# Low part of the shared layer and the base-plus-graph add moved from the Pool engine to the Vector engine in the steady turns, with the Pool's waits and gathers reordered

A Trainium2 kernel in raw Bass, reviewed for correctness before it was run.

## The reference

~~~python
import numpy as np
import jax
import jax.numpy as jnp
def _softmax(x, axis=-1):
    return jax.nn.softmax(x, axis=axis)
def _gelu(x):
    return jax.nn.gelu(x, approximate=True)
def _silu(x):
    return jax.nn.silu(x)
def _sigmoid(x):
    return jax.nn.sigmoid(x)
def _layernorm(x, axis=-1, eps=1e-05):
    m = jnp.mean(x, axis=axis, keepdims=True)
    v = jnp.var(x, axis=axis, keepdims=True)
    return (x - m) / jnp.sqrt(v + eps)
def _scatter_add(tgt, idx, src, axis=0):
    return tgt.at[idx].add(src)
def _segment_sum(src, seg, n):
    return jax.ops.segment_sum(src, seg, n)
kernel_name = 'mk_gps_d1_gnn_r8_305a37'
def setup_inputs(seed: int=0):
    np.random.seed(seed)
    _w = jnp.asarray
    def _rec_inputs():
        import jax
        import jax.numpy as jnp
        _gk = jax.random.key(seed)
        x = -0.0003713 + 1 * jax.random.normal(jax.random.fold_in(_gk, 1), (12500, 256), jnp.float32)
        src = jax.random.randint(jax.random.fold_in(_gk, 2), (200000,), 0, 12500, jnp.int32)
        dst = jnp.minimum((12500 * jax.random.uniform(jax.random.fold_in(_gk, 3), (200000,)) ** 2.0).astype(jnp.int32), 99999)
        _o = jnp.argsort(dst, stable=True)
        src = src[_o]
        dst = dst[_o]
        return (x, src, dst)
    x, src, dst = _rec_inputs()
    def _L0_gnn_setup():
        import jax, jax.numpy as jnp
        import numpy as np
        N, IN_CH, HEADS, OUT_CH, E = (6250, 256, 4, 64, 100000)
        key = jax.random.key(seed)
        k1, k2, k3, k4, k5 = jax.random.split(key, 5)
        x = jax.random.normal(k1, (N, IN_CH), dtype=jnp.float32)
        edge_index = jax.random.randint(k2, (2, E), 0, N, dtype=jnp.int64)
        bw = float(np.sqrt(6.0 / (IN_CH + HEADS * OUT_CH)))
        ba = float(np.sqrt(6.0 / (HEADS + OUT_CH)))
        weight = jax.random.uniform(k3, (IN_CH, HEADS * OUT_CH), jnp.float32, -bw, bw)
        attn_l = jax.random.uniform(k4, (HEADS, OUT_CH), jnp.float32, -ba, ba)
        attn_r = jax.random.uniform(k5, (HEADS, OUT_CH), jnp.float32, -ba, ba)
        return {'x': x, 'edge_index': edge_index, 'weight': weight, 'attn_l': attn_l, 'attn_r': attn_r}
    _L0_gnn_all = _L0_gnn_setup()
    _L0_gnn_in = {k: v for k, v in _L0_gnn_all.items() if k in ('weight', 'attn_l', 'attn_r')}
    del _L0_gnn_all
    def _L0_mix_setup():
        import jax, jax.numpy as jnp
        import numpy as np
        NHEAD = 8
        ATT_EPS = 1e-06
        LN_EPS = 1e-05
        def _layernorm(x, g, b):
            mu = jnp.mean(x, axis=-1, keepdims=True)
            var = jnp.mean(jnp.square(x - mu), axis=-1, keepdims=True)
            return (x - mu) * jax.lax.rsqrt(var + LN_EPS) * g + b
        key = jax.random.key(seed)
        ks = jax.random.split(key, 7)
        N, L, C = (4, 2048, 256)
        s = 1.0 / np.sqrt(C)
        return {'x': jax.random.normal(ks[0], (N, L, C), jnp.float32), 'Wq': jax.random.normal(ks[1], (C, C), jnp.float32) * s, 'Wk': jax.random.normal(ks[2], (C, C), jnp.float32) * s, 'Wv': jax.random.normal(ks[3], (C, C), jnp.float32) * s, 'Wm': jax.random.normal(ks[4], (C, C), jnp.float32) * s, 'W1': jax.random.normal(ks[5], (2 * C, 2 * C), jnp.float32) * (1.0 / np.sqrt(2 * C)), 'W2': jax.random.normal(ks[6], (2 * C, C), jnp.float32) * (1.0 / np.sqrt(2 * C)), 'g1': jnp.ones((C,), jnp.float32), 'b1': jnp.zeros((C,), jnp.float32), 'g2': jnp.ones((C,), jnp.float32), 'b2': jnp.zeros((C,), jnp.float32)}
    _L0_mix_all = _L0_mix_setup()
    _L0_mix_in = {k: v for k, v in _L0_mix_all.items() if k in ('Wq', 'Wk', 'Wv', 'Wm', 'W1', 'W2', 'g1', 'b1', 'g2', 'b2')}
    del _L0_mix_all
    def _L0_ffn_setup():
        import jax, jax.numpy as jnp
        import numpy as np
        B, A = (512, 8)
        IN, OUT = (256, 256)
        SH1, SH2 = (256, 128)
        EH1, EH2 = (128, 64)
        E, TOPK = (4, 2)
        def _shared_mlp(x, W1, b1, W2, b2, W3, b3):
            h = jax.nn.relu(x @ W1 + b1)
            h = jax.nn.relu(h @ W2 + b2)
            return h @ W3 + b3
        def _experts_mlp(x, eW1, eb1, eW2, eb2, eW3, eb3):
            h = jax.nn.relu(jnp.einsum('baf,efh->ebah', x, eW1) + eb1[:, None, None, :])
            h = jax.nn.relu(jnp.einsum('ebah,ehg->ebag', h, eW2) + eb2[:, None, None, :])
            o = jnp.einsum('ebag,ego->ebao', h, eW3) + eb3[:, None, None, :]
            return jnp.moveaxis(o, 0, -1)
        key = jax.random.key(seed)
        ks = jax.random.split(key, 16)
        s = 0.05
        return {'x': jax.random.normal(ks[0], (B, A, IN), jnp.float32), 'sW1': jax.random.normal(ks[1], (IN, SH1), jnp.float32) * s, 'sb1': jnp.zeros((SH1,), jnp.float32), 'sW2': jax.random.normal(ks[2], (SH1, SH2), jnp.float32) * s, 'sb2': jnp.zeros((SH2,), jnp.float32), 'sW3': jax.random.normal(ks[3], (SH2, OUT), jnp.float32) * s, 'sb3': jnp.zeros((OUT,), jnp.float32), 'eW1': jax.random.normal(ks[4], (E, IN, EH1), jnp.float32) * s, 'eb1': jnp.zeros((E, EH1), jnp.float32), 'eW2': jax.random.normal(ks[5], (E, EH1, EH2), jnp.float32) * s, 'eb2': jnp.zeros((E, EH2), jnp.float32), 'eW3': jax.random.normal(ks[6], (E, EH2, OUT), jnp.float32) * s, 'eb3': jnp.zeros((E, OUT), jnp.float32), 'gW': jax.random.normal(ks[7], (IN, E), jnp.float32) * s, 'gb': jnp.zeros((E,), jnp.float32)}
    _L0_ffn_all = _L0_ffn_setup()
    _L0_ffn_in = {k: v for k, v in _L0_ffn_all.items() if k in ('sW1', 'sb1', 'sW2', 'sb2', 'sW3', 'sb3', 'eW1', 'eb1', 'eW2', 'eb2', 'eW3', 'eb3', 'gW', 'gb')}
    del _L0_ffn_all
    return {'x': x, 'src': src, 'dst': dst, 'L0_gnn_weight': _L0_gnn_in['weight'], 'L0_gnn_attn_l': _L0_gnn_in['attn_l'], 'L0_gnn_attn_r': _L0_gnn_in['attn_r'], 'L0_mix_Wq': _L0_mix_in['Wq'], 'L0_mix_Wk': _L0_mix_in['Wk'], 'L0_mix_Wv': _L0_mix_in['Wv'], 'L0_mix_Wm': _L0_mix_in['Wm'], 'L0_mix_W1': _L0_mix_in['W1'], 'L0_mix_W2': _L0_mix_in['W2'], 'L0_mix_g1': _L0_mix_in['g1'], 'L0_mix_b1': _L0_mix_in['b1'], 'L0_mix_g2': _L0_mix_in['g2'], 'L0_mix_b2': _L0_mix_in['b2'], 'L0_ffn_sW1': _L0_ffn_in['sW1'], 'L0_ffn_sb1': _L0_ffn_in['sb1'], 'L0_ffn_sW2': _L0_ffn_in['sW2'], 'L0_ffn_sb2': _L0_ffn_in['sb2'], 'L0_ffn_sW3': _L0_ffn_in['sW3'], 'L0_ffn_sb3': _L0_ffn_in['sb3'], 'L0_ffn_eW1': _L0_ffn_in['eW1'], 'L0_ffn_eb1': _L0_ffn_in['eb1'], 'L0_ffn_eW2': _L0_ffn_in['eW2'], 'L0_ffn_eb2': _L0_ffn_in['eb2'], 'L0_ffn_eW3': _L0_ffn_in['eW3'], 'L0_ffn_eb3': _L0_ffn_in['eb3'], 'L0_ffn_gW': _L0_ffn_in['gW'], 'L0_ffn_gb': _L0_ffn_in['gb']}
def reference(x, src, dst, L0_gnn_weight, L0_gnn_attn_l, L0_gnn_attn_r, L0_mix_Wq, L0_mix_Wk, L0_mix_Wv, L0_mix_Wm, L0_mix_W1, L0_mix_W2, L0_mix_g1, L0_mix_b1, L0_mix_g2, L0_mix_b2, L0_ffn_sW1, L0_ffn_sb1, L0_ffn_sW2, L0_ffn_sb2, L0_ffn_sW3, L0_ffn_sb3, L0_ffn_eW1, L0_ffn_eb1, L0_ffn_eW2, L0_ffn_eb2, L0_ffn_eW3, L0_ffn_eb3, L0_ffn_gW, L0_ffn_gb):
    import jax
    import jax.numpy as jnp
    def _L0_gnn_ref(x, edge_index, weight, attn_l, attn_r):
        import jax, jax.numpy as jnp
        import numpy as np
        N, IN_CH, HEADS, OUT_CH, E = (6250, 256, 4, 64, 100000)
        heads, out_ch = attn_l.shape
        n = x.shape[0]
        xt = jnp.matmul(x, weight).reshape(-1, heads, out_ch)
        row, col = (edge_index[0], edge_index[1])
        alpha_l = jnp.einsum('ehd,hd->eh', xt[row], attn_l)
        alpha_r = jnp.einsum('ehd,hd->eh', xt[col], attn_r)
        alpha = jax.nn.softmax(jax.nn.leaky_relu(alpha_l + alpha_r, 0.01), axis=1)
        tmp = jnp.einsum('nh,nhd->nd', alpha[:n], xt[col[:n]])
        out = jnp.broadcast_to(tmp[:, None, :], (n, heads, out_ch))
        return out.reshape(n, heads * out_ch)
    def _L0_mix_ref(x, Wq, Wk, Wv, Wm, W1, W2, g1, b1, g2, b2):
        import jax, jax.numpy as jnp
        import numpy as np
        NHEAD = 8
        ATT_EPS = 1e-06
        LN_EPS = 1e-05
        def _layernorm(x, g, b):
            mu = jnp.mean(x, axis=-1, keepdims=True)
            var = jnp.mean(jnp.square(x - mu), axis=-1, keepdims=True)
            return (x - mu) * jax.lax.rsqrt(var + LN_EPS) * g + b
        N, L, C = x.shape
        H = NHEAD
        D = C // H
        q = (x @ Wq).reshape(N, L, H, D)
        k = (x @ Wk).reshape(N, L, H, D)
        v = (x @ Wv).reshape(N, L, H, D)
        Q = jax.nn.elu(q) + 1.0
        K = jax.nn.elu(k) + 1.0
        v = v / L
        KV = jnp.einsum('nshd,nshv->nhdv', K, v)
        Z = 1.0 / (jnp.einsum('nlhd,nhd->nlh', Q, K.sum(axis=1)) + ATT_EPS)
        msg = jnp.einsum('nlhd,nhdv,nlh->nlhv', Q, KV, Z) * L
        msg = msg.reshape(N, L, C) @ Wm
        msg = _layernorm(msg, g1, b1)
        h = jnp.concatenate([x, msg], axis=-1) @ W1
        h = jax.nn.relu(h) @ W2
        msg = _layernorm(h, g2, b2)
        return x + msg
    def _L0_ffn_ref(x, sW1, sb1, sW2, sb2, sW3, sb3, eW1, eb1, eW2, eb2, eW3, eb3, gW, gb):
        import jax, jax.numpy as jnp
        import numpy as np
        B, A = (512, 8)
        IN, OUT = (256, 256)
        SH1, SH2 = (256, 128)
        EH1, EH2 = (128, 64)
        E, TOPK = (4, 2)
        def _shared_mlp(x, W1, b1, W2, b2, W3, b3):
            h = jax.nn.relu(x @ W1 + b1)
            h = jax.nn.relu(h @ W2 + b2)
            return h @ W3 + b3
        def _experts_mlp(x, eW1, eb1, eW2, eb2, eW3, eb3):
            h = jax.nn.relu(jnp.einsum('baf,efh->ebah', x, eW1) + eb1[:, None, None, :])
            h = jax.nn.relu(jnp.einsum('ebah,ehg->ebag', h, eW2) + eb2[:, None, None, :])
            o = jnp.einsum('ebag,ego->ebao', h, eW3) + eb3[:, None, None, :]
            return jnp.moveaxis(o, 0, -1)
        all_out = _experts_mlp(x, eW1, eb1, eW2, eb2, eW3, eb3)
        shared = _shared_mlp(x, sW1, sb1, sW2, sb2, sW3, sb3)
        gates = jax.nn.softmax(x @ gW + gb, axis=-1)
        topv, topi = jax.lax.top_k(gates, TOPK)
        topw = jax.nn.softmax(topv, axis=-1)
        sel = jnp.take_along_axis(all_out, topi[:, :, None, :], axis=-1)
        gated = jnp.sum(sel * topw[:, :, None, :], axis=-1)
        return shared + gated
    edge_index = jnp.stack([src, dst])
    xn = _layernorm(x, axis=-1)
    x = x + _L0_gnn_ref(xn, edge_index, L0_gnn_weight, L0_gnn_attn_l, L0_gnn_attn_r) + _L0_mix_ref(xn[None], L0_mix_Wq, L0_mix_Wk, L0_mix_Wv, L0_mix_Wm, L0_mix_W1, L0_mix_W2, L0_mix_g1, L0_mix_b1, L0_mix_g2, L0_mix_b2)[0]
    x = x + _L0_ffn_ref(_layernorm(x, axis=-1)[None], L0_ffn_sW1, L0_ffn_sb1, L0_ffn_sW2, L0_ffn_sb2, L0_ffn_sW3, L0_ffn_sb3, L0_ffn_eW1, L0_ffn_eb1, L0_ffn_eW2, L0_ffn_eb2, L0_ffn_eW3, L0_ffn_eb3, L0_ffn_gW, L0_ffn_gb)[0]
    return x
_drawn_inputs = setup_inputs
def setup_inputs(seed=0):
    import zlib
    import numpy as np
    out = dict(_drawn_inputs(seed))
    spreads = {'L0_mix_g1': (1.0, 0.2),
     'L0_mix_b1': (0.0, 0.1),
     'L0_mix_g2': (1.0, 0.2),
     'L0_mix_b2': (0.0, 0.1),
     'L0_ffn_sb1': (0.0, 0.8),
     'L0_ffn_sb2': (0.0, 0.445),
     'L0_ffn_sb3': (0.0, 0.1),
     'L0_ffn_eb1': (0.0, 0.8),
     'L0_ffn_eb2': (0.0, 0.8),
     'L0_ffn_eb3': (0.0, 0.286),
     'L0_ffn_gb': (0.0, 0.8)}
    factors = {'L0_ffn_eW1': 3.066, 'L0_ffn_eW2': 2.679}
    for name, (base, spread) in spreads.items():
        noise = np.random.default_rng([zlib.crc32(name.encode()), seed]).standard_normal(out[name].shape)
        drawn = base * np.exp(spread * noise) if base else spread * noise
        out[name] = jnp.asarray(drawn.astype(out[name].dtype))
    for name, factor in factors.items():
        out[name] = (out[name] * factor).astype(out[name].dtype)
    return out
~~~

## The kernel before

This version passed the check below.

Parts that the change does not touch are left out, as marked.

~~~python
import math
from contextlib import ExitStack
import concourse.bass as bass
from concourse import mybir
F32 = mybir.dt.float32
F32R = mybir.dt.float32r
I32 = mybir.dt.int32
ALU = mybir.AluOpType
ACT = mybir.ActivationFunctionType
AXX = mybir.AxisListType.X
N_NODES = 12500
C = 256
HEADS, HEAD_CH = 4, 64
MIX_HEADS, MIX_CH = 8, 32
EXPERTS, TOPK = 4, 2
LN_EPS, ATT_EPS = 1e-5, 1e-6
P = 128
R = 128
T = 4
GR = R * T
NG = -(-N_NODES // GR)
LAST_T = 2
LAST_R = (N_NODES - (NG - 1) * GR) // LAST_T
LAST_AT = (NG - 1) * GR
CK = C // P
BANK = 512
LINE, HALF_LINE = 64, 32
MOVING, HELD = 0, 1
XT_W = C + HEADS
XA_W = XT_W + HEADS
KX_W = C + 2
XA_PITCH = KX_PITCH = 288
QUAD = 32
PARTS = (0, 8, 16)
# ... lines 35 to 37 left out
W_AT, W_TOTAL = {}, 0
# ... lines 39 to 42 left out
SEMAPHORES = (
# ... lines 44 to 53 left out
FIRST_LOADS, LATER_LOADS = 3, 27
def gps_layer(nc, A):
    ctx = ExitStack()
    with ctx:
        used = [0]
        def sb(name, shape, dt=F32, stack=ctx, side=None):
            lines = -(-4 * math.prod(shape[1:]) // LINE)
            if side is not None and used[0] % 2 != side:
                stack.enter_context(nc.sbuf_tensor(name + "_side", [P, LINE // 4], F32))
                used[0] += 1
            made = stack.enter_context(nc.sbuf_tensor(name, shape, dt))
            if -(-4 * math.prod(shape[1:]) // HALF_LINE) % 2:
                stack.enter_context(nc.sbuf_tensor(name + "_fill", [P, HALF_LINE // 4], F32))
            used[0] += lines
            return made
        S = {name: ctx.enter_context(nc.semaphore("s_" + name)) for name in SEMAPHORES}
# ... lines 70 to 79 left out
        table_xt = nc.dram_tensor("table_xt", [N_NODES, XT_W], F32)
        table_al = nc.dram_tensor("table_al", [N_NODES, HEADS], F32)
# ... lines 82 to 87 left out
        xT_hi_rows = nc.dram_tensor("xT_hi_table", [NG, P, CK * GR], F32).ap()
        xT_lo_rows = nc.dram_tensor("xT_lo_table", [NG, P, CK * GR], F32).ap()
        rn_rows = nc.dram_tensor("rn_table", [NG, R, 2 * T], F32).ap()
# ... lines 91 to 125 left out
        LX, LM, LY, LZ = (0, 4), 1, 2, 3
# ... lines 127 to 209 left out
        psum = ctx.enter_context(nc.psum_tensor("psum", [P, 8, BANK], F32))
# ... lines 211 to 228 left out
        def steps(eng, step, first, last):
# ... lines 230 to 233 left out
            for i in range(first + 2 * turns, last):
                step(i, i % 2)
        def dma16(v, par):
            return 16 * (v // 2 + 1) if isinstance(v, int) else 8 * (v - par) + 16
        def in_two(dma, out, in_, sem, rows=R):
# ... lines 239 to 241 left out
        def load_idx(sp, v, par):
            n, t = nodes(v), tiles(v)
            for k, of in enumerate((src_rows, dst_rows)):
                sp.dma_start(idx[par][0:n, k, 0:t], group_of(of, v)).then_inc(S[f"idx{par}"], 16)
        def wr(name, chunks):
            at, cols = W_AT[name]
# ... lines 248 to 260 left out
        def _(sp):
# ... lines 262 to 328 left out
            def phase1(v, par):
# ... lines 330 to 336 left out
                if isinstance(v, int) and v == NG - 3:
                    sp.wait_ge(S["xo0"], 4 * dma16(NG - 3, 0))
                    load_xT(0, 0)
                    load_rn(0, 0)
                if isinstance(v, int) and v == NG - 2:
                    sp.wait_ge(S["xo1"], 4 * dma16(NG - 2, 1))
                    load_rn(1, 1)
                if not isinstance(v, int) or v + 1 < NG:
# ... lines 345 to 353 left out
            sp.wait_ge(S["tab1"], 64 * (NG // 2))
            sp.wait_ge(S["xo0"], 4 * dma16(NG - 1, 0))
            sp.wait_ge(S["xo1"], 4 * dma16(NG - 2, 1))
            sp.wait_ge(S["hb_mm"], 1)
            sp.nop().then_inc(S["tables"], 1)
            load_xT(1, 1)
            leave_phase1(sp)
            sp.dma_start(gb_bc[:], A["L0_ffn_gb"].partition_broadcast(R)).then_inc(S["gw"], 16)
            def phase2(i, par, a=True, c=True, more=True, next_xT=True):
                if next_xT:
                    sp.wait_ge(S["xT_free"], i)
                    load_xT(i + 1, 1 - par)
                if a and more:
                    sp.wait_ge(S[f"gath{par}"], 8 * dma16(i, par))
                    load_idx(sp, i + 2, par)
                if c:
# ... lines 370 to 372 left out
                if a and more:
                    sp.wait_ge(S["t"], i + 1)
                    load_x(i + 2, par, "y")
                    load_rn(i + 2, par)
            sp.wait_ge(S["gath0"], 8 * dma16(0, 0))
            load_idx(sp, 2, 0)
            sp.wait_ge(S["xT_free"], 1)
            load_xT(2, 0)
            sp.wait_ge(S["gath1"], 8 * dma16(1, 1))
            load_idx(sp, 3, 1)
            for i in range(2):
# ... lines 384 to 398 left out
        def _(pe):
# ... lines 400 to 432 left out
            def p1_kx(v, par, pair, first=False, last=False):
# ... lines 434 to 443 left out
                if pair == 1:
                    end.then_inc(S["kx"], 1)
            def phase1(v, par, kx=True, more=True):
                p1_k(v, par)
                if more:
# ... lines 449 to 459 left out
            def p2_q(i, par, bank=6):
                pe.wait_ge(S[f"xl{par}"], 2 * dma16(i, par))
                for q in range(CK):
                    last = hidden("Wq", 0, q, bank + q, (xT_hi[par], xT_lo[par]), t=tiles(i))
# ... lines 464 to 550 left out
            def w2_pair(i, pair):
                if pair == 0:
                    pe.wait_ge(S["s1_relu"], 2 * (i - 1))
                else:
                    pe.wait_ge(S["e1_relu"], 4 * (i - 1))
# ... lines 556 to 567 left out
            def second_experts(i, q, t=T):
# ... lines 569 to 573 left out
                last.then_inc(S["e2_mm"], 1)
            def phase2(i, par, second=False):
                xT, mT, zT = (xT_hi[par], xT_lo[par]), (mT_hi, mT_lo), (z_hi, z_lo)
                xT_old = (xT_hi[1 - par], xT_lo[1 - par])
# ... lines 578 to 604 left out
                for e in range(EXPERTS):
                    if e == 1:
                        pe.wait_ge(S["s1_relu"], 2 * (i - 2) + 1)
                        pe.wait_ge(S["lg"], i - 1)
                        pe.transpose(psum[0:R, 5, 0:P], logitsT[:], ident[:]).then_inc(S["lt_mm"], 1)
# ... lines 610 to 615 left out
                p2_expand(i)
                pe.wait_ge(S["s1_lo"], i - 1)
                hidden("sW2", 0, 0, 4, (s1_hi, s1_lo)).then_inc(S["s2_mm"], 1)
                for q in range(2):
                    second_experts(i, q)
# ... lines 621 to 649 left out
            def turn_logits(i):
                pe.wait_ge(S["lg"], i - 1)
                pe.wait_ge(S["s1_relu"], 2 * (i - 2) + 1)
                pe.transpose(psum[0:R, 5, 0:P], logitsT[:], ident[:]).then_inc(S["lt_mm"], 1)
            def turn_gates(i):
                pe.wait_ge(S["gate_rows"], i - 1)
                pe.transpose(psum[:, 5, 0:R], flat(scale_rows), ident[0:R, 0:R]).then_inc(S["scale_t"], 1)
            def second_shared(bank, t=T):
                hidden("sW2", 0, 0, bank, (s1_hi, s1_lo), t=t).then_inc(S["s2_mm"], 1)
            def spread_gates(i, t=T):
                pe.wait_ge(S["scaleT"], i - 1)
# ... lines 661 to 676 left out
            def last_turn():
# ... lines 678 to 695 left out
                pe.wait_ge(S["h_lo"], 2 * i)
                pe.wait_ge(S["s1_relu"], 2 * (i - 1))
                for j in range(t):
                    for k in range(4):
# ... lines 700 to 704 left out
                turn_gates(i)
                pe.wait_ge(S["s1_lo"], i - 1)
                second_shared(S2_BANK)
                for q in range(2):
# ... lines 709 to 720 left out
            def end_turn():
# ... lines 722 to 728 left out
                for e in range(EXPERTS):
                    if e == 1:
                        pe.wait_ge(S["s1_relu"], 2 * (i - 2) + 1)
                    if e == 2:
                        pe.wait_ge(S["out"], i - 2)
# ... lines 734 to 786 left out
        def _(act):
# ... lines 788 to 798 left out
            def p1_copyT(v, par):
# ... lines 800 to 802 left out
                if due(4 * dma16(v - 2, par)):
                    act.wait_ge(S[f"xo{par}"], 4 * dma16(v - 2, par))
                t = tiles(v)
                act.activation(x1T_hi[par][:, :, 0:t * R], colT(0, 2, t), ACT.Copy).then_inc(S["x1T_hi"], 1)
            def phase1(v, par, more=2):
                act.wait_ge(S["k_mm"], v + 1)
                if due(v - 1):
# ... lines 810 to 814 left out
                for pair in range(2):
                    act.wait_ge(S["xt_mm"], 2 * v + pair + 1)
                    if pair == 0:
                        if due(4 * dma16(v - 2, par)):
                            act.wait_ge(S[f"tab{par}"], 4 * dma16(v - 2, par))
                    to = slice(2 * pair, 2 * pair + 2) if t == T else slice(pair, pair + 1)
                    of = slice(4, 6) if t == T else slice(4 + pair, 5 + pair)
# ... lines 822 to 874 left out
            def soft_exp(i, a, c):
                act.wait_ge(S["soft_sub"], i + 1)
                part = slice(0 if c else 1, 2 if a else 1)
                act.activation(soft_e[:, part, :, :], soft[:, part, :, :], ACT.Exp).then_inc(S["soft_exp"], 1)
            def phase2(i, par, second=False):
                act.wait_ge(S["mt"], i)
                act.activation(mT_hi[:], colT(MT2_BANK if second else 0, 2), ACT.Copy).then_inc(S["mT_hi"], 1)
                def first_relu(o):
                    relu_split(relu[0][:, o, :], h_hi[:, o, :], 4 + o, h_bias[:, o:o + 1], 4 * (i - 1) + o + 1,
# ... lines 884 to 927 left out
                query_high(i)
                act.wait_ge(S["s1_lo"], i - 1)
                second_shared(i, 4)
                act.wait_ge(S["h_lo"], 2 * (i - 1) + 1)
# ... lines 932 to 946 left out
            def second_shared(i, bank=S2_BANK, t=T):
# ... lines 948 to 951 left out
                act.drain()
                act.activation(s2_hi[:, 0:n], relu[2][:, 0, 0:n], ACT.Copy).then_inc(S["s2_relu"], 1)
            def second_experts(i, t=T):
                n = t * R
# ... lines 956 to 959 left out
                for q in range(2):
                    act.wait_ge(S["e2g"], 2 * (i - 2) + q + 1)
                    act.activation(h_hi[:, q, 0:n], relu[0][:, q, 0:n], ACT.Copy).then_inc(S["e2_hi"], 1)
            def last_turn():
                i, par, t = NG, NG % 2, LAST_T
# ... lines 965 to 989 left out
                copy_scales(i)
                act.wait_ge(S["s1_lo"], i - 1)
                second_shared(i)
                act.wait_ge(S["h_lo"], 2 * i - 1)
# ... lines 994 to 1049 left out
        def _(dve):
# ... lines 1051 to 1059 left out
            def p1_stats(v, par):
                dve.drain()
                if due(2 * dma16(v, par)):
                    dve.wait_ge(S[f"x{par}"], 2 * dma16(v, par))
                if due(v - 1):
                    dve.wait_ge(S["rs_x1"], v - 1)
                stats(LX[par], range(tiles(v)), lambda j: xb[par][:, j, :])
                aggregate(LX[par], "mv_x1")
            def p1_lowT(v, par):
                dve.wait_ge(S["x1T_hi"], v + 1)
                t = tiles(v)
                now = slice(0, t * R)
                tt(x1T_lo[par][:, :, now], colT(0, 2, t), x1T_hi[par][:, :, now], ALU.subtract).then_inc(S["x1T"], 1)
            def phase1(v, par, more=2):
                if due(v - 1):
                    dve.wait_ge(S["kx"], v - 1)
# ... lines 1076 to 1085 left out
                dve.drain()
                stt(k, rows4(2, t), 1.0, k, ALU.add, ALU.max).then_inc(S["kf"], 1)
                if more >= 1:
                    p1_lowT(v + 1, 1 - par)
# ... lines 1090 to 1099 left out
            dve.drain()
            tt(wk_lo[:], wk_raw[:], wk_hi[:], ALU.subtract).then_inc(S["wk_split"], 1)
            for half, (of, done) in enumerate((("x1T_hi_first", "x1T_first"), ("x1T_hi", "x1T"))):
                part = slice(2 * half * R, 2 * (half + 1) * R)
                dve.wait_ge(S[of], 1)
                tt(x1T_lo[0][:, :, part], colT(4 * half, 2, 2), x1T_hi[0][:, :, part], ALU.subtract).then_inc(S[done], 1)
            dve.wait_ge(S["w_first"], 16 * FIRST_LOADS)
            for s in range(2):
# ... lines 1108 to 1115 left out
            dve.drain()
            tt(wx_lo[:, :, 0:XA_W], wx_raw[:], wx_hi[:, :, 0:XA_W], ALU.subtract).then_inc(S["w_split1"], 1)
            phase1(0, 0)
            phase1(1, 1)
# ... lines 1120 to 1151 left out
            def second_parts(n):
                dve.wait_ge(S["w_hi"], n + 1)
                lo, hi = plain_parts[n]
                tt(w_lo[:, lo:hi], w_raw[:, lo:hi], w_hi[:, lo:hi], ALU.subtract).then_inc(S["w_lo"], 1)
                if n == 1:
                    for k in range(4):
# ... lines 1158 to 1165 left out
            def feature_high(i, bank=6):
                dve.wait_ge(S["q_exp"], i + 1)
                t = tiles(i)
                now = qf[:, :, 0:t * R]
                stt(now, colT(bank, 2, t), 0.0, now, ALU.max, ALU.add).then_inc(S["q"], 1)
            for v in range(NG - 3, NG):
                phase1(v, v % 2, more=NG - 1 - v)
# ... lines 1173 to 1194 left out
            def soft_chain_in(i, par, a, c, bank=5, at=0):
                if a:
                    dve.wait_ge(S[f"gath{par}"], 8 * dma16(i, par))
                    tt(soft[:, 1, :, :], ag[par][:], xg[par][:, :, C:C + HEADS], ALU.add)
                    dve.drain()
# ... lines 1200 to 1209 left out
                dve.drain()
                tt(s, s, m.unsqueeze(3).broadcast_to(s.shape), ALU.subtract).then_inc(S["soft_sub"], 1)
            def soft_views(t, a, c):
                lo, hi = (0 if c else 1), (2 if a else 1)
# ... lines 1214 to 1236 left out
            def top_weights(i):
# ... lines 1238 to 1254 left out
                at = PARTS[1]
                tt(scale_rows[:, :, at:at + EXPERTS], top_e[:], top_hi[:], ALU.subtract).then_inc(S["gate_rows"], 1)
            def one_over_den(i, bank=6):
                dve.wait_ge(S["den"], i + 1)
# ... lines 1259 to 1267 left out
                for j in range(t):
                    part = slice(j * QUAD, (j + 1) * QUAD)
                    last = stt(rdenT[part, j * R:(j + 1) * R], rden_hi[part, 0:R], low_rows[part, QUAD:QUAD + 1],
                               psum[part, bank, P:P + R], ALU.mult, ALU.add)
                last.then_inc(S["den_rows"], 1)
            def y_stats_end(i, t=T):
# ... lines 1274 to 1277 left out
            def residual(v, par, tiles, signal=True):
                if 0 in tiles:
                    if due(4 * dma16(v, par)):
                        dve.wait_ge(S[f"y{par}"], 4 * dma16(v, par))
                for j in tiles:
                    last = stt(base[:, j, :], xb[par][:, j, :], rn2[par][:, 0, j:j + 1], b2_bc[:], ALU.mult, ALU.add)
                if T - 1 in tiles and signal:
                    last.then_inc(S["t"], 1)
            def graph_layer(v, par):
                dve.drain()
                if due(v):
                    dve.wait_ge(S["base"], v)
                for h in range(HEADS):
                    for j in range(tiles(v)):
                        part = xg[par][:, j, h * HEAD_CH:(h + 1) * HEAD_CH]
                        al = soft_e[:, 1, j, h:h + 1]
                        if h == 0:
                            last = ts(gnn[:, j, :], part, al, rn2[par][:, 1, j:j + 1], ALU.mult, ALU.add)
                        else:
                            last = stt(gnn[:, j, :], part, al, gnn[:, j, :], ALU.mult, ALU.add)
                    if h == HEADS - 1:
                        last.then_inc(S["gnn"], 1)
                    dve.drain()
            def phase2(i, par, a=True, b=True, c=True, more=True, second=False):
                if b:
                    residual(i - 1, 1 - par, (0,))
                if b and not second:
                    dve.wait_ge(S["mT_hi"], i)
                    tt(mT_lo[:], colT(0, 2), mT_hi[:], ALU.subtract).then_inc(S["mT"], 1)
                if b and not second:
                    graph_layer(i - 1, 1 - par)
                if a and not second:
                    feature_low(i, Q_BANK)
                    feature_high(i, Q_BANK)
                if b and second:
                    residual(i - 1, 1 - par, (1, 2, 3), signal=False)
                if c:
                    if due(i - 1):
                        dve.wait_ge(S["z_hi"], i - 1)
                    tt(z_lo[:], colT(0, 2), z_hi[:], ALU.subtract).then_inc(S["zT"], 1)
                if b and not second:
                    residual(i - 1, 1 - par, (1, 2, 3))
                if second:
                    graph_layer(i - 1, 1 - par)
                    dve.drain().then_inc(S["t"], 1)
                    bv = base[:].rearrange("p j (h d) -> p j h d", h=HEADS)
                    tt(bv, bv, gnn[:].unsqueeze(2).broadcast_to([R, T, HEADS, HEAD_CH]), ALU.add).then_inc(S["base"], 1)
                    dve.wait_ge(S["s1_relu"], 2 * (i - 1))
                    tt(s1_lo[:], relu[2][:], s1_hi[:], ALU.subtract).then_inc(S["s1_lo"], 1)
                if a:
                    one_over_den(i, Q_BANK)
                if c:
                    soft_chain_in(i, par, a, c)
                    dve.drain()
                    compare(i)
                    soft_chain_out(i, a, c)
                    top_weights(i)
                if b:
                    if due(2 * i - 1):
                        dve.wait_ge(S["w2"], 2 * i - 1)
                    if due(i - 1):
                        dve.wait_ge(S["rs_y"], i - 1)
                    stats(LY, (0, 1), lambda j: rowt(0, j))
                if b and not c:
                    y_stats_end(i)
                if a:
                    t = tiles(i)
                    now = slice(0, t * R)
                    for q in range(CK):
                        dve.wait_ge(S["dx"], 2 * i + q + 1)
                        tt(qf[:, q, now], qf[:, q, now], colT(6 + q, t=t), ALU.mult).then_inc(S["q_den"], 1)
                    for q in range(CK):
                        dve.wait_ge(S["qz_hi"], 2 * i + q + 1)
                        last = tt(z_lo[:, q, now], qf[:, q, now], z_hi[:, q, now], ALU.subtract)
                    last.then_inc(S["qz"], 1)
                if b and c:
                    y_stats_end(i)
                if c:
                    if due(2 * (i - 1)):
                        dve.wait_ge(S["e2_relu"], 2 * (i - 1))
                    if due(i - 1):
                        dve.wait_ge(S["gb"], i - 1)
                    for q in range(2):
                        tt(relu[0][:, q, :], relu[0][:, q, :], colT(4 + q), ALU.mult).then_inc(S["e2g"], 1)
                if a:
                    if due(i):
                        dve.wait_ge(S["rs_m"], i)
                    for pair in range(2):
                        dve.wait_ge(S["m_mm"], 2 * i + pair + 1)
                        stats(LM, pair_of(pair, t), lambda j: rowt(6, j, t))
                    aggregate(LM, "mv_m")
                if c:
                    for q in range(2):
                        if due(2 * (i - 2) + q + 1):
                            dve.wait_ge(S["e2_hi"], 2 * (i - 2) + q + 1)
                        last = tt(h_lo[:, q, :], relu[0][:, q, :], h_hi[:, q, :], ALU.subtract)
                    last.then_inc(S["e2_lo"], 1)
                if b:
                    if due(i):
                        dve.wait_ge(S["rs_y"], i)
                    if due(2 * dma16(i - 3, 1 - par)):
                        dve.wait_ge(S[f"st{1 - par}"], 2 * dma16(i - 3, 1 - par))
                    for j in range(T):
                        last = stt(xmid[1 - par][:, j, :], rowt(0, j), rs[LY][:, j:j + 1], g2_bc[:],
# ... lines 1382 to 1384 left out
                    if due(i):
                        dve.wait_ge(S["base"], i)
                    tt(xmid[1 - par][:], xmid[1 - par][:], base[:], ALU.add).then_inc(S["xmid"], 1)
                    dve.drain()
                    if due(i - 1):
                        dve.wait_ge(S["rs_z"], i - 1)
                    stats(LZ, range(T), lambda j: xmid[1 - par][:, j, :])
                    aggregate(LZ, "mv_z")
                if a and not c:
                    dve.drain()
                    soft_chain_in(i, par, a, c)
                    soft_chain_out(i, a, c)
                if c:
                    if due(i - 1):
                        dve.wait_ge(S["out_mm"], i - 1)
                    tt(xmid[par][:], xmid[par][:], rows4(2), ALU.add).then_inc(S["out"], 1)
            def gated(i, t=T):
                now = slice(0, t * R)
                dve.wait_ge(S["gb"], i - 1)
                for q in range(2):
                    dve.wait_ge(S["e2_relu"], 2 * (i - 2) + q + 1)
                    tt(relu[0][:, q, now], relu[0][:, q, now], colT(4 + q, t=t), ALU.mult).then_inc(S["e2g"], 1)
                for q in range(2):
                    dve.wait_ge(S["e2_hi"], 2 * (i - 2) + q + 1)
                    last = tt(h_lo[:, q, now], relu[0][:, q, now], h_hi[:, q, now], ALU.subtract)
                last.then_inc(S["e2_lo"], 1)
            def s2_low(i, t=T):
                now = slice(0, t * R)
                dve.wait_ge(S["s2_relu"], i - 1)
                tt(s2_lo[:, now], relu[2][:, 0, now], s2_hi[:, now], ALU.subtract).then_inc(S["t_s2"], 1)
            def z_low(i, t=T):
                now = slice(0, t * R)
                dve.wait_ge(S["z_hi"], i - 1)
                tt(z_lo[:, :, now], colT(0, 2, t), z_hi[:, :, now], ALU.subtract).then_inc(S["zT"], 1)
            def last_turn():
                i, par, t = NG, NG % 2, LAST_T
# ... lines 1421 to 1423 left out
                dve.wait_ge(S["mT_hi"], i)
                tt(mT_lo[:, :, now], colT(0, 2, t), mT_hi[:, :, now], ALU.subtract).then_inc(S["mT"], 1)
                graph_layer(i - 1, 1 - par)
                z_low(i)
# ... lines 1428 to 1439 left out
                y_stats_end(i, t)
                dve.wait_ge(S["s1_relu"], 2 * (i - 1))
                tt(s1_lo[:], relu[2][:], s1_hi[:], ALU.subtract).then_inc(S["s1_lo"], 1)
                dve.wait_ge(S["rs_y"], i)
                dve.wait_ge(S[f"st{1 - par}"], 2 * dma16(i - 3, 1 - par))
                for j in range(t):
                    last = stt(to[:, j, :], rowt(0, j, t), rs[LY][:, j:j + 1], g2_bc[:], ALU.mult, ALU.mult)
# ... lines 1447 to 1455 left out
            def end_turn():
# ... lines 1457 to 1466 left out
                last.then_inc(S["out"], 1)
                dve.wait_ge(S["s1_relu"], 2 * (i - 1))
                tt(s1_lo[:, :, now], relu[2][:, :, now], s1_hi[:, :, now], ALU.subtract).then_inc(S["t_s1"], 1)
                soft_chain_out(i, False, True)
                top_weights(i)
                s2_low(i, t)
                dve.wait_ge(S["gb"], i - 1)
                for q in range(2):
                    dve.wait_ge(S["e2_relu"], 2 * (i - 2) + q + 1)
                    tt(relu[0][:, q, now], relu[0][:, q, now], colT(4 + q, t=t), ALU.mult).then_inc(S["e2g"], 1)
                for q, done in enumerate(("t_e2", "e2_lo")):
                    dve.wait_ge(S["e2_hi"], 2 * (i - 2) + q + 1)
                    tt(h_lo[:, q, now], relu[0][:, q, now], h_hi[:, q, now], ALU.subtract).then_inc(S[done], 1)
                for j in range(t):
                    at = xmid[par][:, j, :]
                    dve.wait_ge(S["out_mm"], i - 2 + j + 1)
                    tt(at, at, psum[0:R, END_OUT[j], 0:C], ALU.add).then_inc(S["t_out"], 1)
            def over_den(i, bank):
                for q in range(CK):
# ... lines 1486 to 1499 left out
            def turn0():
# ... lines 1501 to 1506 left out
                tt(g_lo[:], psum[:, 5, :].rearrange("p (q n) -> p q n", q=CK), g_hi[:],
                   ALU.subtract).then_inc(S["g_split"], 1)
                query_low(0)
                dve.drain()
# ... lines 1511 to 1515 left out
            def turn1():
                one_over_den(1, 2)
                leave_phase1(dve)
                dve.wait_ge(S["mT_hi"], 1)
                tt(mT_lo[:], colT(0, 2), mT_hi[:], ALU.subtract).then_inc(S["mT"], 1)
                soft_chain_out(0, True, False)
                graph_layer(0, 0)
# ... lines 1523 to 1530 left out
                bv = base[:].rearrange("p j (h d) -> p j h d", h=HEADS)
                tt(bv, bv, gnn[:].unsqueeze(2).broadcast_to([R, T, HEADS, HEAD_CH]), ALU.add).then_inc(S["base"], 1)
                y_stats_end(1)
                dve.wait_ge(S["mT_hi"], 2)
                tt(mT_lo[:], colT(MT2_BANK, 2), mT_hi[:], ALU.subtract).then_inc(S["mT"], 1)
                dve.wait_ge(S["rs_y"], 1)
                for j in range(T):
                    last = stt(xmid[0][:, j, :], rowt(0, j), rs[LY][:, j:j + 1], g2_bc[:], ALU.mult, ALU.mult)
                last.then_inc(S["y"], 1)
                dve.drain()
                tt(xmid[0][:], xmid[0][:], base[:], ALU.add).then_inc(S["xmid"], 1)
                dve.drain()
                stats(LZ, range(T), lambda j: xmid[0][:, j, :])
# ... lines 1544 to 1560 left out
        def _(pool):
            ptt, pts = pool.tensor_tensor, pool.tensor_scalar
            def rstd(which, mvs, count, done, plus_one=None):
                if due(count):
                    pool.wait_ge(S[mvs], count)
                ptt(veps[which][:], mv[which][:, :, 1], eps[:], ALU.add)
                pts(nmean[which][:], mv[which][:, :, 0], -1.0, None, ALU.mult)
                pool.drain()
                ptt(rs[which][:], veps[which][:], neg_half[:], ALU.pow)
                pool.drain()
                if plus_one is not None:
                    pts(plus_one, rs[which][:], 1.0, None, ALU.add)
                ptt(nm[which][:], nmean[which][:], rs[which][:], ALU.mult).then_inc(S[done], 1)
            pool.memset(ident[:], 0.0)
            pool.memset(neg_half[:], -0.5)
            pool.memset(eps[:], LN_EPS)
            pool.drain()
            pool.affine_select(out=ident[:], in_=ident[:], compare_op=ALU.not_equal, fill=1.0, base=0,
                               pattern=[[-1, P]], channel_multiplier=1).then_inc(S["ident"], 1)
            rstd(LX[0], "mv_x1", 1, "rs_x1", plus_one=rn1[0][:, 0, :])
            pool.memset(gate_w[:], 0.0)
            pool.memset(ob_raw[0:QUAD, :], 0.0)
            pool.memset(out_bias[:].bitcast(F32), 0.0).then_inc(S["zeroed"], 1)
            for n in range(2):
                pool.memset(xr_hi[n][:, :, C:C + 1].bitcast(F32), 1.0)
                pool.memset(xr_hi[n][:, :, C + 1:C + 2].bitcast(F32), 0.0)
                last = pool.memset(xr_lo[n][:, :, C:C + 2].bitcast(F32), 0.0)
            last.then_inc(S["xr_ones"], 1)
            def p1_rstd(v, par):
                if due(T * (v - 1)):
                    pool.wait_ge(S["xn1"], T * (v - 1))
                if due(4 * dma16(v - 2, par)):
                    pool.wait_ge(S[f"xo{par}"], 4 * dma16(v - 2, par))
                rstd(LX[par], "mv_x1", v + 1, "rs_x1", plus_one=rn1[par][:, 0, :])
            def phase1(v, par, more=True):
                pool.wait_ge(S["xr_hi"], v + 1)
                if due(v - 1):
                    pool.wait_ge(S["kx"], v - 1)
                ptt(xr_lo[par][:, :, 0:C], xn1[par][:], xr_hi[par][:, :, 0:C], ALU.subtract).then_inc(S["x_split"], 1)
                if more:
                    p1_rstd(v + 2, par)
                pool.wait_ge(S["k_hi"], v + 1)
                ptt(k_lo[par][:], kf[par][:], k_hi[par][:], ALU.subtract).then_inc(S["k_split"], 1)
            p1_rstd(1, 1)
            phase1(0, 0)
            pool.memset(beats[:], 1.0)
            pool.memset(scale_rows[:], 0.0)
            pool.drain()
            for at in (PARTS[0], PARTS[2]):
                pool.memset(scale_rows[:, :, at + EXPERTS:at + EXPERTS + 1], 1.0)
            for n, sign in ((0, 1), (1, -1)):
                last = pool.affine_select(out=beats[:, :, n, :], in_=beats[:, :, n, :], compare_op=ALU.is_gt, fill=0.0,
                                          base=0, pattern=[[sign, EXPERTS], [-sign, EXPERTS]], channel_multiplier=0)
            last.then_inc(S["masks"], 1)
            phase1(1, 1)
            steps(pool, phase1, 2, NG - 3)
            for v in range(NG - 3, NG):
                phase1(v, v % 2, more=v + 2 < NG)
            pool.drain().then_inc(S["p1_pool"], 1)
            def gathers(par, tiles):
                for j in tiles:
                    pool.indirect_dma_start(xg[par][:, j, :], None, table_xt.ap(), bass.IndirectOffsetOnAxis(
                        idx[par][:, 1, j:j + 1], 0)).then_inc(S[f"gath{par}"], 16)
                    pool.indirect_dma_start(ag[par][:, j, :], None, table_al.ap(), bass.IndirectOffsetOnAxis(
                        idx[par][:, 0, j:j + 1], 0)).then_inc(S[f"gath{par}"], 16)
            def low(out, src, hi, done):
                ptt(out, src, hi, ALU.subtract).then_inc(S[done], 1)
            def phase2(i, par, a=True, b=True, c=True, more=True, seam=False):
                ahead = a and more and b
                if a:
                    gathers(par, (2, 3))
                if b:
                    for n in range(2):
                        if due(4 * (i - 1) + 2 * n + 2):
                            pool.wait_ge(S["h_relu"], 4 * (i - 1) + 2 * n + 2)
                        low(h_lo[:, 2 * n:2 * n + 2, :], relu[n][:], h_hi[:, 2 * n:2 * n + 2, :], "h_lo")
                if c and not seam:
                    if due(2 * (i - 1)):
                        pool.wait_ge(S["s1_relu"], 2 * (i - 1))
                    low(s1_lo[:], relu[2][:], s1_hi[:], "s1_lo")
                if b:
                    if due(i):
                        pool.wait_ge(S["t"], i)
                    if due(i):
                        pool.wait_ge(S["gnn"], i)
                    if ahead:
                        pool.wait_ge(S[f"idx{1 - par}"], 2 * dma16(i + 1, 1 - par))
                    if not seam:
                        bv = base[:].rearrange("p j (h d) -> p j h d", h=HEADS)
                        ptt(bv, bv, gnn[:].unsqueeze(2).broadcast_to([R, T, HEADS, HEAD_CH]),
                            ALU.add).then_inc(S["base"], 1)
                    if ahead:
                        gathers(1 - par, (0, 1))
                if c:
                    if due(i - 1):
                        pool.wait_ge(S["s2_relu"], i - 1)
                    low(s2_lo[:], relu[2][:, 0, :], s2_hi[:], "s2_lo")
                if b:
                    if due(i - 1):
                        pool.wait_ge(S["y"], i - 1)
                    rstd(LY, "mv_y", i, "rs_y")
                if a:
                    if due(T * i):
                        pool.wait_ge(S["m_norm"], T * i)
                    rstd(LM, "mv_m", i + 1, "rs_m")
                if b:
                    if due(T * (i - 1)):
                        pool.wait_ge(S["z_norm"], T * (i - 1))
                    rstd(LZ, "mv_z", i, "rs_z")
            def last_turn():
                i, now = NG, slice(0, LAST_T * R)
                for n in range(2):
                    pool.wait_ge(S["h_relu"], 4 * (i - 1) + 2 * n + 2)
                    low(h_lo[:, 2 * n:2 * n + 2, now], relu[n][:, :, now], h_hi[:, 2 * n:2 * n + 2, now], "h_lo")
                rstd(LY, "mv_y", i, "rs_y")
                pool.wait_ge(S["z_norm"], T * (i - 1))
                rstd(LZ, "mv_z", i, "rs_z")
            def turn0():
                pool.wait_ge(S["tables"], 1)
                pool.wait_ge(S["idx0"], 2 * dma16(0, 0))
                gathers(0, range(T))
                pool.wait_ge(S["idx1"], 2 * dma16(1, 1))
                gathers(1, (0, 1))
                pool.drain()
                rstd(LM, "mv_m", 1, "rs_m")
                gathers(1, (2, 3))
                pool.drain()
            def turn1():
                for n in range(2):
                    pool.wait_ge(S["h_relu"], 2 * n + 2)
                    low(h_lo[:, 2 * n:2 * n + 2, :], relu[n][:], h_hi[:, 2 * n:2 * n + 2, :], "h_lo")
                pool.wait_ge(S["m_norm"], T)
                rstd(LM, "mv_m", 2, "rs_m")
                rstd(LY, "mv_y", 1, "rs_y")
                rstd(LZ, "mv_z", 1, "rs_z")
                pool.wait_ge(S["gnn"], 1)
                pool.wait_ge(S["idx0"], 2 * dma16(2, 0))
                gathers(0, (0, 1))
            turn0()
            turn1()
            phase2(2, 0, seam=True)
            steps(pool, phase2, 3, NG - 1)
            phase2(NG - 1, (NG - 1) % 2, more=False)
            last_turn()
_INS = ["x", "src", "dst", "L0_gnn_weight", "L0_gnn_attn_l", "L0_gnn_attn_r", "L0_mix_Wq", "L0_mix_Wk", "L0_mix_Wv",
        "L0_mix_Wm", "L0_mix_W1", "L0_mix_W2", "L0_mix_g1", "L0_mix_b1", "L0_mix_g2", "L0_mix_b2", "L0_ffn_sW1",
        "L0_ffn_sb1", "L0_ffn_sW2", "L0_ffn_sb2", "L0_ffn_sW3", "L0_ffn_sb3", "L0_ffn_eW1", "L0_ffn_eb1",
        "L0_ffn_eW2", "L0_ffn_eb2", "L0_ffn_eW3", "L0_ffn_eb3", "L0_ffn_gW", "L0_ffn_gb"]
def kernel(**inputs):
    import numpy as np
    import concourse.bacc as bacc
    from concourse.bass_utils import run_bass_kernel_spmd
    nc = bacc.Bacc("TRN2", target_bir_lowering=False, num_devices=1)
    arrays, aps = {}, {}
    for name in _INS:
        a = np.ascontiguousarray(inputs[name])
        arrays[f"in_{name}"] = a
        aps[name] = nc.dram_tensor(f"in_{name}", a.shape, mybir.dt.from_np(a.dtype), kind="ExternalInput").ap()
    aps["out"] = nc.dram_tensor("out_0", (N_NODES, C), F32, kind="ExternalOutput").ap()
    gps_layer(nc, aps)
    r = run_bass_kernel_spmd(nc, [arrays], core_ids=[0])
    return r.results[0]["out_0"]
~~~

## The change

In the steady turns the Pool engine no longer computes `s1_lo` or adds the graph output to `base`. The Vector engine, which already does both in turn 2, does them right after `top_weights`. The Pool can then issue the next group's first two gather pairs straight after the `h_lo` splits, with the `gnn` and `idx` waits placed ahead of the second split. The `seam` special case on the Pool goes away because every turn now has the same shape.

~~~diff
--- before.py
+++ after.py
@@ -1331,8 +1331,13 @@
                     dve.drain()
                     compare(i)
                     soft_chain_out(i, a, c)
                     top_weights(i)
+                if b and c and not second:
+                    dve.wait_ge(S["s1_relu"], 2 * (i - 1))
+                    tt(s1_lo[:], relu[2][:], s1_hi[:], ALU.subtract).then_inc(S["s1_lo"], 1)
+                    bv = base[:].rearrange("p j (h d) -> p j h d", h=HEADS)
+                    tt(bv, bv, gnn[:].unsqueeze(2).broadcast_to([R, T, HEADS, HEAD_CH]), ALU.add).then_inc(S["base"], 1)
                 if b:
                     if due(2 * i - 1):
                         dve.wait_ge(S["w2"], 2 * i - 1)
                     if due(i - 1):
@@ -1624,34 +1629,22 @@
                     pool.indirect_dma_start(ag[par][:, j, :], None, table_al.ap(), bass.IndirectOffsetOnAxis(
                         idx[par][:, 0, j:j + 1], 0)).then_inc(S[f"gath{par}"], 16)
             def low(out, src, hi, done):
                 ptt(out, src, hi, ALU.subtract).then_inc(S[done], 1)
-            def phase2(i, par, a=True, b=True, c=True, more=True, seam=False):
+            def phase2(i, par, a=True, b=True, c=True, more=True):
                 ahead = a and more and b
                 if a:
                     gathers(par, (2, 3))
                 if b:
                     for n in range(2):
+                        if n == 1 and ahead:
+                            pool.wait_ge(S["gnn"], i)
+                            pool.wait_ge(S[f"idx{1 - par}"], 2 * dma16(i + 1, 1 - par))
                         if due(4 * (i - 1) + 2 * n + 2):
                             pool.wait_ge(S["h_relu"], 4 * (i - 1) + 2 * n + 2)
                         low(h_lo[:, 2 * n:2 * n + 2, :], relu[n][:], h_hi[:, 2 * n:2 * n + 2, :], "h_lo")
-                if c and not seam:
-                    if due(2 * (i - 1)):
-                        pool.wait_ge(S["s1_relu"], 2 * (i - 1))
-                    low(s1_lo[:], relu[2][:], s1_hi[:], "s1_lo")
-                if b:
-                    if due(i):
-                        pool.wait_ge(S["t"], i)
-                    if due(i):
-                        pool.wait_ge(S["gnn"], i)
-                    if ahead:
-                        pool.wait_ge(S[f"idx{1 - par}"], 2 * dma16(i + 1, 1 - par))
-                    if not seam:
-                        bv = base[:].rearrange("p j (h d) -> p j h d", h=HEADS)
-                        ptt(bv, bv, gnn[:].unsqueeze(2).broadcast_to([R, T, HEADS, HEAD_CH]),
-                            ALU.add).then_inc(S["base"], 1)
-                    if ahead:
-                        gathers(1 - par, (0, 1))
+                if ahead:
+                    gathers(1 - par, (0, 1))
                 if c:
                     if due(i - 1):
                         pool.wait_ge(S["s2_relu"], i - 1)
                     low(s2_lo[:], relu[2][:, 0, :], s2_hi[:], "s2_lo")
@@ -1697,9 +1690,9 @@
                 pool.wait_ge(S["idx0"], 2 * dma16(2, 0))
                 gathers(0, (0, 1))
             turn0()
             turn1()
-            phase2(2, 0, seam=True)
+            phase2(2, 0)
             steps(pool, phase2, 3, NG - 1)
             phase2(NG - 1, (NG - 1) % 2, more=False)
             last_turn()
 _INS = ["x", "src", "dst", "L0_gnn_weight", "L0_gnn_attn_l", "L0_gnn_attn_r", "L0_mix_Wq", "L0_mix_Wk", "L0_mix_Wv",
~~~

## The check

The check is the build for the chip, then a run in the instruction-level simulator with its race detector on. The run must end, and the outputs must be finite and agree with the reference within bounds. The ways it can end:

A. it passes
B. a data race: two accesses to the same memory (SBUF, PSUM or DRAM) that nothing orders, a PSUM bank conflict among them
C. a semaphore race: a wait that different increments can meet, or an increment or clear that is not ordered with a wait and can change what the wait sees
D. deadlock or hang: instructions wait on each other for ever, whether the build finds the cycle, the simulator stops, or the run times out
E. NaN or inf turns up in an output or on the way
F. wrong values: finite, but they differ from the reference by more than the check allows
G. a read of memory that was never written or still holds another tile's data, or an access out of bounds
H. the build refuses the kernel: no space, an operand or instruction that the hardware rules do not allow, or a check of the builder such as low-precision accumulation
I. the chip stops the program with an error

## The review, before the run

**Counts.** Before, `base` was raised by DVE in turns 1 and 2 and by Pool from turn 3 on. Now `if b and c and not second` raises it once per steady turn on DVE, while turn 2 keeps its own add. After turn i the value is still i. This meets `dve.wait_ge(S["base"], i)` before the `xmid` add and `wait_ge(S["base"], v)` in `graph_layer`. `s1_lo` likewise reaches i-1 in turn i, as PE and ACT expect. Every Pool call had `c=True`, so changing the guard from `b` to `b and c` loses no increment. The last turn keeps its own code.

**`base` and `gnn` on DVE.** `residual` writes `base` earlier in the same turn. `soft_chain_in` and the `dve.drain()` after it stand between that write and the in-place add. `graph_layer` drains after every head, so `gnn` has landed. The later `xmid` read waits on `base`. The next `graph_layer` drains and waits on `base` before it overwrites `gnn`. The Pool needed its `t` wait only for its own read of `base`, so dropping it is sound.

**`s1_lo`, `relu[2]`, `s1_hi`.** The inputs come from ACT and are covered by the wait `s1_relu >= 2*(i-1)`: 4 at i=3, two per turn. ACT overwrites `relu[2]` in `second_shared` only after `act.wait_ge(S["s1_lo"], i - 1)`. PE's read of the old `s1_lo` in turn i-1 ends in `s2_mm`. ACT takes that up before it raises `s1_relu` in turn i, so DVE is ordered behind the read. The last turn's DVE write already relied on that path.

**Lost Pool-to-others edges.** `s1_lo` and `base` used to tell PE, ACT and DVE that the Pool had finished `h_lo`.
- ACT waits on `h_lo` itself before reusing `relu[0]`.
- PE must wait on `h_lo` for W2. ACT's next write of `relu[1]` waits for an `h_mm` that comes later in PE order.
- DVE writes `h_lo[:, 0:2]` only after `e2_relu`, which follows ACT's `h_lo` wait, and after the W2 waits.
- Turn 2 already ran with both signals coming from DVE, which supports this.

**Deadlock on DVE.** The new wait sits just before the `w2 >= 2*i-1` wait. `w2_pair(i, 0)` itself waits for `s1_relu 2*(i-1)`, so DVE waits for nothing it would not have needed next. PE waits for `s1_lo` after the logits transpose and `p2_expand`, and DVE's earlier needs (`den`, `lt_mm`) come before that point. ACT's `query_high` needs `q_den`, which DVE raises after the softmax, so `soft_exp` must already precede ACT's `s1_lo` wait.

**Deadlock on Pool.** `gnn >= i` now precedes the second `h_lo`. In steady turns `graph_layer` needs only `mT_hi` and earlier work. In turn 2 it follows the `z_lo` subtract, so it needs `z_hi`. W2, the consumer of that `h_lo`, waits on `s1_relu`, which comes after z, so there is no cycle. `idx` for i+1 is loaded by SP in its turn i-1, after `gath` of i-1. For i=2 it is loaded before SP's steady turns. Neither depends on Pool turn i.

**Gather buffers.** `gathers(1 - par, (0, 1))` overwrites what `graph_layer(i-1)` read, and `gnn i` guards it. Tiles 2 and 3 in the next turn rest on that same wait. At i=NG-1, `ahead` is false, so there is neither a wait nor a gather. SP's `gath` wait for i-1 precedes its `idx` load, so the count cannot be met early.

**Remaining Pool work.** `s2_lo` still waits on `s2_relu`, and each `rstd` keeps its own `mv` and consumer waits.

**Build and numerics.** The same `tt` forms, views and dtypes already run in the `second` branch. Loop-valued expressions such as `2 * (i - 1)` are already used in waits. The arithmetic is the same fp32 subtract and add.

**Least trust.** The order of PE and ACT around the `s1_lo` wait deserves the least, since parts of those streams are not shown and the signal now comes later, behind the gathers and the softmax.

A 0.89, B 0.04, C 0.01, D 0.03, E 0.005, F 0.01, G 0.005, H 0.01, I 0.00

Forecast: A

## The result

The version passed the check. It also gave the right result on a Trainium2 chip.

## Which parts matter

Each of these was run through the same check:

- the change without its part at lines 1335 to 1335 (from `if b:`) of the kernel before: deadlocked ("DeadlockException: Deadlock detected! / simulate(): machine quiescent with 34 timeline(s) still parked — deadlock: /   core 0 I-2047: parked on DeviceAcquire { device: Engine { engine: PE, component: WAIT_STAGE }, role: OTHER, parts: DeviceParts { mask: 65535, mode: 0 } }")
- the change without its part at lines 1634 to 1634 (from `if due(4 * (i - 1) + 2 * n + 2):`) of the kernel before: failed with a data race ("RaceCondition: Single-core race (core 0) / READ(idx1) without proper synchronization with prior op WRITE(idx1) that updates s_idx1 to 64, but this READ only waited on s_idx1 >= 32. The prior op is SDMA packets on HWDGE queue of SP (qSPDynamicHW) engines 0,1,2,3,4,5,6,7,8,9,10,11,12,13,14,15 (#305 on engine 0). / Prior Instruction I-448 :  SP DMACopy out=[dt.int32@idx1_set+4:[[8, 128], [1, 4]]] in=[dt.int32@in_dst_set+1536:[[4, 128], [1, 4]]] queue=qSPDynamicHW mode=Copy oob_is_err=True cce_op=AluOpType.bypass single_packet=False ant_dge_precooked=True  u")

## Why

The change moves two producers from Pool to DVE and moves two Pool waits. In the printed code each moved increment appears once per steady turn, and each moved wait once in every turn that gathers ahead, before its consumer.

**The increments.** In turn 2, the `second` branch raises `s1_lo` to 1 and `base` to 2 on DVE, as before. From turn 3 the new block under `if b and c and not second` raises each once, where Pool did before. PE and ACT wait on `S["s1_lo"], i - 1`, which is 2 at i = 3. DVE waits on `S["base"], i` before the `xmid` add.

The run without the new block decides this. With Pool's producers deleted and no replacement, `s1_lo` stays at 1 and `base` at 2. The simulator reported a deadlock in which the first instruction named is parked on acquiring PE's wait stage. The message does not name the semaphore. In code order PE reaches `pe.wait_ge(S["s1_lo"], i - 1)` after `p2_expand(i)`, and nothing later in any printed steady turn would raise it, so that is the likely place.

**Data of the new block.** The wait `S["s1_relu"], 2 * (i - 1)` orders ACT's `relu[2]` and `s1_hi` before the subtract. ACT passes its own `s1_lo` wait before `second_shared`, which writes `relu[2]` again. `graph_layer` ends each head with `dve.drain()`, so `gnn` is complete. The `residual` writes to `base` come before the `dve.drain()` between `soft_chain_in` and `compare(i)`. Placing the add ahead of that drain without another one would remove an ordering point. That was not run.

**The Pool waits.** `gathers(1 - par, (0, 1))` reads `idx[1 - par]` and overwrites `xg` and `ag` of that parity. The `idx` wait orders the first and the `gnn` wait the second. Both now stand in the `n == 1` trip of the `h_lo` loop, still before the gathers.

The run without that insertion gave a race on `idx1`. Its numbers can be counted. Source offset 1536 is 3 × 512, so the write loads group 3. `2 * dma16(3, 1)` is 2 × 16 × (3 // 2 + 1) = 64, the value named in the message. The only wait left on that semaphore in the Pool's stream is `turn0`'s `2 * dma16(1, 1)` = 32. The first gather in code order with this fault is in Pool's turn 2, `phase2(2, 0)`. Dropping only the `gnn` wait, which protects what `graph_layer` reads from `xg`, was not run.

**No new cycle.** On DVE the `s1_relu` wait comes just before the `w2` wait. PE's `w2_pair(i, 0)` waits for the same `s1_relu` value, so DVE asks for nothing it would not need next. On Pool, `gnn` of turn i precedes the second `h_lo`. SP loads the indices of group i + 1 after the gathers of group i - 1, so that wait does not depend on Pool's turn i.

**Dropped waits.** Pool's `t` wait directly guarded only its own `base` add. Its `s1_relu` wait is implied by `s2_relu`: ACT raises that after its `s1_lo` wait, and DVE raises `s1_lo` after waiting on `s1_relu`.

**Not settled.** Parts of the ACT and PE streams are left out above, so their freedom from a cycle rests on the passing run. No time was shown.

## On a chip

The version gave the right result on a Trainium2 chip, so little stays open on correctness. The Vector engine skill page says that back-to-back dependent Vector operations can read stale data on silicon, and that in the cases measured a semaphore, one intervening Vector operation or forced strict ordering removed it. For the new `base` add the code has `dve.drain()` before it and the `base` wait after it.

## The review in hindsight

The forecast was right. What decided it was the count, "After turn i the value is still i", together with the DVE deadlock step that set the new `s1_relu` wait beside the `w2` wait and PE's `w2_pair(i, 0)`. The deadlock without the DVE block bears out the first.

One step was left implicit. Under "Gather buffers" the review rightly credits `gnn` with guarding the gathered buffers ("and `gnn i` guards it"), and of SP's `idx` load it says that "the count cannot be met early". It does not say outright that the moved `idx` wait orders SP's index load before the gathers read `idx`, and the run without the insertion failed on exactly that, 32 waited for against 64 needed. Counting `2 * dma16(3, 1)` against `turn0`'s wait shows from the code that the wait is needed.

The place named as least trusted, PE and ACT around `s1_lo`, is where the deadlock without the DVE block most likely begins.

## What to carry to other kernels

When a producer moves to another engine, check that its increment is made once per turn in the new place for every turn the old one served; the run without the new producer deadlocked. When the waits around it move too, list for each wait every later instruction that relied on it, including asynchronous ones such as gathers that read an index buffer. A wait met in an earlier turn does not cover a reload: put numbers on both, as with 32 against 64 here.
